# First-group setup reworked: L0 bias through TensorE, constants rehoused, expert loads spread out, L0 slices issued in pairs

A Trainium2 kernel in raw Bass, reviewed for correctness before it was run.

## The reference

~~~python
import numpy as np
import jax
import jax.numpy as jnp
def _softmax(x, axis=-1):
    return jax.nn.softmax(x, axis=axis)
def _gelu(x):
    return jax.nn.gelu(x, approximate=True)
def _silu(x):
    return jax.nn.silu(x)
def _sigmoid(x):
    return jax.nn.sigmoid(x)
def _layernorm(x, axis=-1, eps=1e-05):
    m = jnp.mean(x, axis=axis, keepdims=True)
    v = jnp.var(x, axis=axis, keepdims=True)
    return (x - m) / jnp.sqrt(v + eps)
def _scatter_add(tgt, idx, src, axis=0):
    return tgt.at[idx].add(src)
def _segment_sum(src, seg, n):
    return jax.ops.segment_sum(src, seg, n)
kernel_name = 'mk_cond_resid_d2_seqx_r2_81a4c7'
def setup_inputs(seed: int=0):
    np.random.seed(seed)
    _w = jnp.asarray
    def _rec_inputs():
        import jax
        import jax.numpy as jnp
        _rk = jax.random.key(seed)
        x = -0.0003929 + 0.9999 * jax.random.normal(jax.random.fold_in(_rk, 1), (64, 128, 512), jnp.float32)
        _lenS = 128 - jax.random.randint(jax.random.fold_in(_rk, 7), (64,), 0, max(1, 128 // 4) + 1, jnp.int32)
        _lenS2 = 128 - jax.random.randint(jax.random.fold_in(_rk, 8), (64,), 0, max(1, 128 // 4) + 1, jnp.int32)
        itok_B_0_63 = jax.random.randint(jax.random.fold_in(_rk, 11), (64,), 0, 64, jnp.int32)
        itok_B_0_15 = jax.random.randint(jax.random.fold_in(_rk, 12), (64,), 0, 16, jnp.int32)
        return (x, itok_B_0_63, itok_B_0_15)
    x, itok_B_0_63, itok_B_0_15 = _rec_inputs()
    def _L0_cond_setup():
        import jax, jax.numpy as jnp
        import numpy as np
        NUM_CATEGORIES = 64
        INPUT_DIM = 512
        HIDDEN_DIM = 512
        B = 128
        S = 64
        key = jax.random.key(seed)
        kx, kc, kw = jax.random.split(key, 3)
        x = jax.random.normal(kx, (B, S, INPUT_DIM), dtype=jnp.float32)
        cat_ids = jax.random.randint(kc, (B,), 0, NUM_CATEGORIES, dtype=jnp.int32)
        W = 0.02 * jax.random.normal(kw, (NUM_CATEGORIES, INPUT_DIM, HIDDEN_DIM), dtype=jnp.float32)
        b = jnp.zeros((NUM_CATEGORIES, HIDDEN_DIM), dtype=jnp.float32)
        return {'x': x, 'cat_ids': cat_ids, 'W': W, 'b': b}
    _L0_cond_all = _L0_cond_setup()
    _L0_cond_in = {k: v for k, v in _L0_cond_all.items() if k in ('W', 'b')}
    del _L0_cond_all
    def _L1_cond_setup():
        import jax, jax.numpy as jnp
        import numpy as np
        B, N, DIM = (32, 512, 512)
        HID = 2048
        PART = 128
        OUT = 512
        SHARED = OUT - PART
        E = 16
        key = jax.random.key(seed)
        ks = jax.random.split(key, 8)
        s = 0.02
        return {'x': jax.random.normal(ks[0], (B, N, DIM), dtype=jnp.float32), 'indices': jax.random.randint(ks[1], (B,), 0, E, dtype=jnp.int64), 'fc1_w': jax.random.normal(ks[2], (HID, DIM), dtype=jnp.float32) * s, 'fc1_b': jnp.zeros((HID,), dtype=jnp.float32), 'fc2_w': jax.random.normal(ks[3], (SHARED, HID), dtype=jnp.float32) * s, 'fc2_b': jnp.zeros((SHARED,), dtype=jnp.float32), 'experts_w': jax.random.normal(ks[4], (E, PART, HID), dtype=jnp.float32) * s, 'experts_b': jnp.zeros((E, PART), dtype=jnp.float32)}
    _L1_cond_all = _L1_cond_setup()
    _L1_cond_in = {k: v for k, v in _L1_cond_all.items() if k in ('fc1_w', 'fc1_b', 'fc2_w', 'fc2_b', 'experts_w', 'experts_b')}
    del _L1_cond_all
    return {'x': x, 'itok_B_0_63': itok_B_0_63, 'itok_B_0_15': itok_B_0_15, 'L0_cond_W': _L0_cond_in['W'], 'L0_cond_b': _L0_cond_in['b'], 'L1_cond_fc1_w': _L1_cond_in['fc1_w'], 'L1_cond_fc1_b': _L1_cond_in['fc1_b'], 'L1_cond_fc2_w': _L1_cond_in['fc2_w'], 'L1_cond_fc2_b': _L1_cond_in['fc2_b'], 'L1_cond_experts_w': _L1_cond_in['experts_w'], 'L1_cond_experts_b': _L1_cond_in['experts_b']}
def reference(x, itok_B_0_63, itok_B_0_15, L0_cond_W, L0_cond_b, L1_cond_fc1_w, L1_cond_fc1_b, L1_cond_fc2_w, L1_cond_fc2_b, L1_cond_experts_w, L1_cond_experts_b):
    import jax
    import jax.numpy as jnp
    def _L0_cond_ref(x, cat_ids, W, b):
        import jax, jax.numpy as jnp
        import numpy as np
        NUM_CATEGORIES = 64
        INPUT_DIM = 512
        HIDDEN_DIM = 512
        B = 128
        S = 64
        selected_W = W[cat_ids]
        selected_b = b[cat_ids]
        out = jnp.einsum('bsd,bdh->bsh', x, selected_W) + selected_b[:, None, :]
        return out
    def _L1_cond_ref(x, indices, fc1_w, fc1_b, fc2_w, fc2_b, experts_w, experts_b):
        import jax, jax.numpy as jnp
        import numpy as np
        B, N, DIM = (32, 512, 512)
        HID = 2048
        PART = 128
        OUT = 512
        SHARED = OUT - PART
        E = 16
        h = jax.nn.gelu(jnp.einsum('bnd,hd->bnh', x, fc1_w) + fc1_b, approximate=False)
        shared = jnp.einsum('bnh,sh->bns', h, fc2_w) + fc2_b
        We = experts_w[indices]
        be = experts_b[indices]
        expert_x = jnp.einsum('bnh,bph->bnp', h, We) + be[:, None, :]
        return jnp.concatenate([shared, expert_x], axis=-1)
    x = x + _L0_cond_ref(x, itok_B_0_63, L0_cond_W, L0_cond_b)
    x = x + _L1_cond_ref(x, itok_B_0_15, L1_cond_fc1_w, L1_cond_fc1_b, L1_cond_fc2_w, L1_cond_fc2_b, L1_cond_experts_w, L1_cond_experts_b)
    return x
_drawn_inputs = setup_inputs
def setup_inputs(seed=0):
    import zlib
    import numpy as np
    out = dict(_drawn_inputs(seed))
    spreads = {'L0_cond_b': (0.0, 0.1),
     'L1_cond_fc1_b': (0.0, 0.1),
     'L1_cond_fc2_b': (0.0, 0.1),
     'L1_cond_experts_b': (0.0, 0.1)}
    factors = {}
    for name, (base, spread) in spreads.items():
        noise = np.random.default_rng([zlib.crc32(name.encode()), seed]).standard_normal(out[name].shape)
        drawn = base * np.exp(spread * noise) if base else spread * noise
        out[name] = jnp.asarray(drawn.astype(out[name].dtype))
    for name, factor in factors.items():
        out[name] = (out[name] * factor).astype(out[name].dtype)
    return out
~~~

## The kernel before

This version passed the check below.

~~~python
import concourse.bass as bass
from concourse import mybir
from contextlib import ExitStack
F32 = mybir.dt.float32
F32R = mybir.dt.float32r
I32 = mybir.dt.int32
ALU = mybir.AluOpType
ACT = mybir.ActivationFunctionType
P = 128
DGE_SCRATCH = 1024
def build(nc, x, cat_ids, exp_ids, l0_w, l0_b, fc1_w, fc1_b, fc2_w, fc2_b, exp_w, exp_b, out):
    B, S, D = x.shape
    HID = fc1_w.shape[0]
    SHARED = fc2_w.shape[0]
    PART = exp_w.shape[1]
    assert S == P and PART == P and D == 4 * P and SHARED + PART == D
    GB = 4
    NG = B // GB
    KD = D // P
    NC = HID // P
    assert NC == GB * KD
    NS = SHARED // P
    NQ = HID // D
    QUAD = 4
    WSLOTS = 4
    PSLOTS = 3
    Q = 32
    NPREP = NC + NS * NQ
    ctx = ExitStack()
    with ctx:
        def sb(name, shape, dt=F32):
            return ctx.enter_context(nc.sbuf_tensor(name, shape, dt))
        def pb(name):
            return ctx.enter_context(nc.psum_tensor(name, [P, 512], F32))
        def sem(name):
            return ctx.enter_context(nc.semaphore(name))
        w1 = sb("w1", [P, 2, KD, HID], F32R)
        W2_SIZE = 2 * NC * SHARED
        RING_SIZE = 2 * 2 * (GB // 2) * (3 * P)
        w2e = sb("w2e", [P, W2_SIZE + RING_SIZE], F32R)
        w2 = w2e[:, 0:W2_SIZE].rearrange("p (w c n) -> p w c n", w=2, c=NC)
        ring = w2e[:, W2_SIZE:].rearrange("p (s w q v n) -> p s w q v n", s=2, w=2, q=GB // 2, v=3)
        b1 = sb("b1", [P, NC])
        b2_all = sb("b2_all", [P, SHARED])
        ident = sb("ident", [P, P])
        cats = sb("cats", [1, B], I32)
        exps = sb("exps", [1, B], I32)
        w_raw = sb("w_raw", [P, WSLOTS, D])
        w_split = sb("w_split", [P, 2, 2, D], F32R)
        x_raw = sb("x_raw", [P, D])
        x_blocks = sb("x_blocks", [P, D])
        x_whole_t = sb("x_whole_t", [P, D])
        x_t = sb("x_t", [P, 2, KD, S], F32R)
        b0_all = sb("b0_all", [P, D])
        y = sb("y", [P, GB, D])
        y_t = sb("y_t", [P, 2, KD, GB, S], F32R)
        prep_raw = sb("prep_raw", [P, 2, D])
        g_raw = sb("g_raw", [P, 2, GB * S])
        h = sb("h", [P, 2, 2, GB * S], F32R)
        e_blocks = sb("e_blocks", [P, 2, GB, QUAD * P])
        e_whole = sb("e_whole", [P, GB * P])
        b1_rows = e_blocks[0:NC, 1, 0, 0:P]
        be_all = sb("be_all", [P, GB, PART])
        resid = sb("resid", [P, GB, D])
        ps_out = [pb(f"ps_out{b}") for b in range(GB)]
        ps_h = pb("ps_h")
        ps_y = pb("ps_y")
        ps_e = pb("ps_e")
        ps_t = pb("ps_t")
        consts_in = sem("consts_in")
        cats_in = sem("cats_in")
        exps_in = sem("exps_in")
        prep_in = [sem(f"prep_in{i}") for i in range(PSLOTS)]
        w_in = [sem(f"w_in{i}") for i in range(WSLOTS)]
        x_blocks_in = sem("x_blocks_in")
        x_in = sem("x_in")
        first_x_in = [sem(f"first_x_in{b}") for b in range(GB)]
        b0_in = sem("b0_in")
        be_in = sem("be_in")
        e_in = [sem(f"e_in{i}") for i in range(2)]
        out_stored = sem("out_stored")
        ident_zeroed = sem("ident_zeroed")
        ident_ready = sem("ident_ready")
        xb_ready = sem("xb_ready")
        resid_ready = sem("resid_ready")
        b1_turned = sem("b1_turned")
        prep_turned = sem("prep_turned")
        x_turned = sem("x_turned")
        y_turned = sem("y_turned")
        e_turned = sem("e_turned")
        l0_done = sem("l0_done")
        fc1_done = sem("fc1_done")
        fc2_done = sem("fc2_done")
        b1_ready = sem("b1_ready")
        prep_hi = sem("prep_hi")
        w_hi = sem("w_hi")
        x_hi = sem("x_hi")
        y_hi = sem("y_hi")
        e_hi = sem("e_hi")
        gelu_done = sem("gelu_done")
        prep_lo = sem("prep_lo")
        w_lo = sem("w_lo")
        x_lo = sem("x_lo")
        y_lo = sem("y_lo")
        e_lo = sem("e_lo")
        h_hi = sem("h_hi")
        h_lo = sem("h_lo")
        last_ready = sem("last_ready")
        y_ready = sem("y_ready")
        out_ready = sem("out_ready")
        def after(eng, s, value):
            if not (isinstance(value, int) and value <= 0):
                eng.wait_ge(s, value)
        def first(G):
            return isinstance(G, int) and G == 0
        def fc2_tiles(q):
            return [("fc2", NS - 1, q)] + [("fc2", n, q) for n in range(NS - 1)]
        PREP = ([("fc1", m) for m in range(2)] + fc2_tiles(0) + [("fc1", m) for m in range(2, 6)] + fc2_tiles(1)
                + [("fc1", m) for m in range(6, 10)] + fc2_tiles(2) + [("fc1", m) for m in range(10, 14)]
                + fc2_tiles(3) + [("fc1", m) for m in range(14, NC)])
        PREP_FIRST = 5
        PREP_RATE = 2
        assert len(PREP) == NPREP and NPREP - PREP_FIRST <= PREP_RATE * NC
        def prep_beside(j):
            return range(PSLOTS) if j == 0 else [t for t in range(PSLOTS, PREP_FIRST) if j == 2 + KD * (t - PSLOTS + 1)]
        def prep_in_step(g, c, n):
            t = PREP_FIRST + PREP_RATE * c + n
            return t if first(g) and t < NPREP else None
        def prep_count(*tile):
            return PREP.index(tile) + 1
        def prep_bank(t):
            return ps_out[t % GB] if t < PREP_FIRST else ps_t
        def prep_slot(t):
            return t % PSLOTS if t < PREP_FIRST else t % 2
        def prep_tile(t):
            return g_raw[:, 1, :] if prep_slot(t) == 2 else prep_raw[:, prep_slot(t), :]
        def prep_earlier(t):
            return [u for u in range(t) if prep_slot(u) == prep_slot(t)]
        def prep_later(u):
            return [t for t in range(PSLOTS, NPREP) if max(prep_earlier(t)) == u]
        def prep_dst(t, half):
            if PREP[t][0] == "fc1":
                m = PREP[t][1]
                return w1[:, half, :, m * P:(m + 1) * P]
            _, n, q = PREP[t]
            return w2[:, half, 4 * q:4 * q + 4, n * P:(n + 1) * P]
        def hidden_rows(c):
            return (c % QUAD) * (NC // QUAD) + c // QUAD
        def prep_src(t):
            if PREP[t][0] == "fc1":
                m = hidden_rows(PREP[t][1])
                return fc1_w[m * P:(m + 1) * P, :]
            _, n, q = PREP[t]
            return fc2_w[n * P:(n + 1) * P, :].rearrange("p (k u h) -> u p k h", k=QUAD, h=P)[q]
        def experts_of(slot, half):
            return ring[:, slot, half, :, 0:3:2, :]
        def fc2_columns(c, slot, half, b):
            shared = (half * NC + c) * SHARED
            second = W2_SIZE + ((slot * 2 + half) * (GB // 2) + b // 2) * 3 * P + (b % 2) * P
            return bass.AP(w2e, shared, [[W2_SIZE + RING_SIZE, P], [second - shared, 2], [1, 2 * P]])
        def experts_arrived(g, quad):
            return 16 * GB * (P // Q) * (g * (NC // QUAD // 2) + quad // 2 + 1)
        def h_bank(c):
            return ps_h if c % 2 else ps_e
        def x_whole(G):
            return four(ps_t if first(G) else x_whole_t)
        def x_halves(G, b):
            return h[:, 1, :, :].rearrange("p w (k s) -> p w k s", k=KD) if first(G) and b % 2 else x_t
        def l0_bank(G, b):
            return ps_h if first(G) and b % 2 else ps_y
        def y_bank(G, b):
            if first(G):
                return ps_y if b == GB - 1 else ps_e
            return ps_e if b % 2 else ps_t
        def four(bank):
            return bank[:, :].rearrange("p (k n) -> p k n", k=4)
        def groups(eng, body):
            body(0, True)
            with eng.Fori(1, NG - 1) as g:
                body(g, True)
            body(NG - 1, False)
        block = ctx.enter_context(nc.Block())
        def load_prep(eng, t):
            if t is None:
                return
            after(eng, prep_turned, max(prep_earlier(t), default=-1) + 1)
            dst = prep_tile(t) if PREP[t][0] == "fc1" else prep_tile(t).rearrange("p (k h) -> p k h", k=QUAD)
            eng.dma_start(dst, prep_src(t)).then_inc(prep_in[prep_slot(t)], 16)
        @block.sync
        def _(sp):
            def index(table, position, count):
                return sp.value_load(table[0:1, bass.ds(position, 1)], min_val=0, max_val=count - 1)
            def load_x(G, b):
                after(sp, y_ready, G * GB + b)
                sp.dma_start(x_raw[:, :], x[bass.ds(G * GB + b, 1), :, :].rearrange("o s d -> (o s) d"))\
                  .then_inc(x_in, 16)
            def load_first_x(b):
                sp.dma_start(resid[:, b, :], x[b, :, :]).then_inc(first_x_in[b], 16)
            def load_x_blocks(G, b):
                after(sp, x_turned, G * GB + b)
                for i in range(P // Q):
                    src = x[bass.ds(G * GB + b, 1), :, :].rearrange("o (j q) (k i r) -> i q k (o j) r", q=Q, k=KD, r=Q)[i]
                    sp.dma_start(x_blocks[i * Q:(i + 1) * Q, :].rearrange("q (k j r) -> q k j r", k=KD, r=Q), src)\
                      .then_inc(x_blocks_in, 16)
            def load_l0(G, b, k):
                if k == 0:
                    load_l0.cat = index(cats, G * GB + b, l0_w.shape[0])
                    if not first(G):
                        load_x_blocks(G, b)
                after(sp, w_lo, G * NC + b * KD + k - WSLOTS + 1)
                sp.dma_start(w_raw[:, k, :], l0_w[bass.ds(load_l0.cat, 1), k * P:(k + 1) * P, :]
                             .rearrange("o d n -> (o d) n")).then_inc(w_in[k], 16)
                if k == 0:
                    after(sp, xb_ready, G * GB + b)
                    sp.dma_start(b0_all[:, :], l0_b[bass.ds(load_l0.cat, 1), :].to_broadcast([P, D]))\
                      .then_inc(b0_in, 16)
                if k == 2 and not first(G):
                    load_x(G, b)
            def load_experts(g, quad, idx, batches):
                after(sp, e_turned, g * NC + QUAD * (quad - 1))
                if first(g) and quad == 1:
                    sp.wait_ge(b1_turned, 1)
                for b in batches:
                    for i in range(P // Q):
                        src = exp_w[bass.ds(idx[b], 1), :, :]\
                            .rearrange("o (j q) (c u i r) -> u i q c (o j) r", q=Q, c=QUAD, i=P // Q, r=Q)[quad, i]
                        sp.dma_start(e_blocks[i * Q:(i + 1) * Q, quad % 2, b, :]
                                     .rearrange("q (c j r) -> q c j r", c=QUAD, r=Q), src).then_inc(e_in[quad % 2], 16)
            def load_expert_bias(g, idx):
                after(sp, resid_ready, g * GB)
                for b in range(GB):
                    sp.dma_start(be_all[:, b, :], exp_b[bass.ds(idx[b], 1), :].to_broadcast([P, PART]))\
                      .then_inc(be_in, 16)
            def store(g):
                for b in range(GB):
                    after(sp, out_ready, g * GB + b + 1)
                    sp.dma_start(out[bass.ds(g * GB + b, 1), :, :].rearrange("o s d -> (o s) d"), resid[:, b, :])\
                      .then_inc(out_stored, 16)
            sp.dma_start(cats[:, :], cat_ids.rearrange("(o n) -> o n", o=1)).then_inc(cats_in, 16)
            load_first_x(0)
            sp.wait_ge(cats_in, 16)
            first_experts = []
            for j in range(NC):
                load_l0(0, j // KD, j % KD)
                if j % KD == KD - 2 and j // KD + 1 < GB:
                    load_first_x(j // KD + 1)
                if j == KD:
                    sp.wait_ge(exps_in, 16)
                if KD <= j < KD + GB:
                    first_experts.append(index(exps, j - KD, exp_w.shape[0]))
                if j == 1:
                    sp.dma_start(exps[:, :], exp_ids.rearrange("(o n) -> o n", o=1)).then_inc(exps_in, 16)
                    sp.dma_start(b1_rows, fc1_b.rearrange("(c p) -> c p", p=P)).then_inc(consts_in, 16)
                    sp.dma_start(b2_all[:, :], fc2_b.rearrange("(o n) -> o n", o=1).to_broadcast([P, SHARED]))\
                      .then_inc(consts_in, 16)
            load_l0(1, 0, 0)
            load_experts(0, 0, first_experts, range(GB))
            load_expert_bias(0, first_experts)
            def body(g, more):
                idx = first_experts if first(g) else [index(exps, g * GB + b, exp_w.shape[0]) for b in range(GB)]
                for c in range(NC):
                    if c % QUAD in (1, 2):
                        batches = range(2) if c % QUAD == 1 else range(2, GB)
                        if c + QUAD < NC:
                            load_experts(g, c // QUAD + 1, idx, batches)
                        elif more:
                            if c % QUAD == 1:
                                next_idx = [index(exps, (g + 1) * GB + b, exp_w.shape[0]) for b in range(GB)]
                            load_experts(g + 1, 0, next_idx, batches)
                    if more and c == NC - 1:
                        load_expert_bias(g + 1, next_idx)
                    if c == WSLOTS and not first(g):
                        store(g - 1)
                    if more and not (first(g) and c == 0):
                        load_l0(g + 1, c // KD, c % KD)
                if not more:
                    store(g)
            groups(sp, body)
            sp.wait_ge(out_stored, 16 * B)
        @block.gpsimd
        def _(pool):
            nc.gpsimd.memset(ident[:, :], 0.0).then_inc(ident_zeroed, 1)
            pool.wait_ge(ident_zeroed, 1)
            nc.gpsimd.affine_select(out=ident[:, :], in_=ident[:, :], compare_op=ALU.not_equal, fill=1.0,
                                    base=0, pattern=[[-1, P]], channel_multiplier=1).then_inc(ident_ready, 1)
            def add_b0(G, b):
                if first(G):
                    pool.wait_ge(first_x_in[b], 16)
                    after(pool, y_ready, b)
                    source = resid[:, b, :]
                else:
                    after(pool, x_in, 16 * ((G - 1) * GB + b + 1))
                    source = x_raw[:, :]
                after(pool, b0_in, 16 * (G * GB + b + 1))
                nc.gpsimd.tensor_tensor(x_raw[:, :], source, b0_all[:, :], ALU.add).then_inc(xb_ready, 1)
            def add_out_bias(G, b):
                after(pool, y_turned, G * GB + b + 1)
                after(pool, out_stored, G * GB * 16)
                if first(G) and b == 0:
                    pool.wait_ge(x_turned, GB)
                if b == 0:
                    after(pool, be_in, (G + 1) * GB * 16)
                nc.gpsimd.tensor_tensor(resid[:, b, 0:SHARED], y[:, b, 0:SHARED], b2_all[:, :], ALU.add)
                nc.gpsimd.tensor_tensor(resid[:, b, SHARED:D], y[:, b, SHARED:D], be_all[:, b, :], ALU.add)\
                    .then_inc(resid_ready, 1)
            for b in range(GB):
                add_b0(0, b)
            pool.wait_ge(consts_in, 16 * 2)
            def body(g, more):
                for step, b in (("x", 0), ("y", 0), ("x", 1), ("y", 1), ("y", 2), ("y", 3), ("x", 2), ("x", 3)):
                    if step == "y":
                        add_out_bias(g, b)
                    elif more:
                        add_b0(g + 1, b)
            groups(pool, body)
        @block.scalar
        def _(act):
            def w_high(G, j):
                after(act, w_in[j % WSLOTS], 16 * (G * (NC // WSLOTS) + j // WSLOTS + 1))
                after(act, l0_done, G * NC + j - 1)
                nc.scalar.copy(w_split[:, j % 2, 0, :], w_raw[:, j % WSLOTS, :]).then_inc(w_hi, 1)
            def x_high(G, b):
                after(act, x_turned, G * GB + b + 1)
                after(act, l0_done, G * NC + (b - 1 if first(G) else b) * KD)
                nc.scalar.copy(x_halves(G, b)[:, 0, :, :], x_whole(G)).then_inc(x_hi, 1)
            def y_high(G, b):
                after(act, y_turned, G * GB + b + 1)
                nc.scalar.copy(y_t[:, 0, :, b, :], four(y_bank(G, b))).then_inc(y_hi, 1)
            def e_high(g, c):
                after(act, e_turned, g * NC + c + 1)
                after(act, fc2_done, (g * NC + c - 1) * GB)
                nc.scalar.copy(experts_of(c % 2, 0), e_whole[:, :].rearrange("p (q v n) -> p q v n", q=GB // 2, v=2))\
                    .then_inc(e_hi, 1)
            def prep_high(t):
                if t is None:
                    return
                act.wait_ge(prep_turned, t + 1)
                nc.scalar.copy(prep_dst(t, 0), four(prep_bank(t))).then_inc(prep_hi, 1)
                for u in prep_later(t):
                    load_prep(act, u)
            def gelu(g, c):
                after(act, fc1_done, g * NC + c + 1)
                after(act, h_lo, g * NC + c - 1)
                nc.scalar.activation(g_raw[:, c % 2, :], h_bank(c)[:, :], ACT.Gelu, bias=b1[:, hidden_rows(c):hidden_rows(c) + 1])\
                    .then_inc(gelu_done, 1)
            for t in range(PSLOTS):
                load_prep(act, t)
            act.wait_ge(ident_ready, 1)
            nc.scalar.activation(g_raw[:, 0, 0:1], ident[:, 0:1], ACT.Gelu)
            for j in range(NC):
                if j > 0 and j + 1 < NC:
                    w_high(0, j + 1)
                if j % KD == 1 and j > KD:
                    y_high(0, j // KD - 1)
                if j % KD == KD - 1 and j + 1 < NC:
                    x_high(0, j // KD + 1)
                for t in prep_beside(j):
                    if t == PSLOTS - 1:
                        x_high(0, 0)
                        w_high(0, 0)
                        w_high(0, 1)
                    prep_high(t)
                if j == 2:
                    act.wait_ge(b1_turned, 1)
                    nc.scalar.copy(b1[:, :], ps_e[:, 0:NC]).then_inc(b1_ready, 1)
            y_high(0, GB - 1)
            act.wait_ge(b1_ready, 1)
            def body(g, more):
                for c in range(NC):
                    if more:
                        w_high(g + 1, c)
                        if c % KD == 0:
                            x_high(g + 1, c // KD)
                    e_high(g, c)
                    gelu(g, c)
                    for n in range(PREP_RATE):
                        prep_high(prep_in_step(g, c, n))
                if more:
                    for b in range(GB):
                        y_high(g + 1, b)
            groups(act, body)
        @block.vector
        def _(dve):
            def minus(dst, whole, high):
                return nc.vector.tensor_tensor(dst, whole, high.bitcast(F32), ALU.subtract)
            def prep_low(t):
                if t is None:
                    return
                dve.wait_ge(prep_hi, t + 1)
                minus(prep_dst(t, 1), four(prep_bank(t)), prep_dst(t, 0)).then_inc(prep_lo, 1)
            def w_low(G, j):
                after(dve, w_hi, G * NC + j + 1)
                minus(w_split[:, j % 2, 1, :], w_raw[:, j % WSLOTS, :], w_split[:, j % 2, 0, :]).then_inc(w_lo, 1)
            def turn_x(G, b):
                after(dve, x_blocks_in, 16 * (P // Q) * ((G - 1) * GB + b + 1))
                after(dve, x_lo, G * GB + b)
                nc.vector.transpose(x_whole_t[:, :], x_blocks[:, :]).then_inc(x_turned, 1)
            def x_low(G, b):
                after(dve, x_hi, G * GB + b + 1)
                minus(x_halves(G, b)[:, 1, :, :], x_whole(G), x_halves(G, b)[:, 0, :, :]).then_inc(x_lo, 1)
            def y_low(G, b):
                after(dve, y_hi, G * GB + b + 1)
                minus(y_t[:, 1, :, b, :], four(y_bank(G, b)), y_t[:, 0, :, b, :]).then_inc(y_lo, 1)
            def y_sum(G, b):
                after(dve, l0_done, G * NC + (b + 1) * KD)
                after(dve, xb_ready, G * GB + b + 1)
                after(dve, resid_ready, (G - 1) * GB + b + 1)
                nc.vector.tensor_tensor(y[:, b, :], l0_bank(G, b)[:, :], x_raw[:, :], ALU.add).then_inc(y_ready, 1)
            def turn_e(g, c):
                if c % QUAD == 0:
                    quad = c // QUAD
                    after(dve, e_in[quad % 2], experts_arrived(g, quad))
                after(dve, e_lo, g * NC + c)
                off = (c % QUAD) * P
                nc.vector.transpose(e_whole[:, :], e_blocks[:, (c // QUAD) % 2, :, off:off + P]).then_inc(e_turned, 1)
            def e_low(g, c):
                after(dve, e_hi, g * NC + c + 1)
                minus(experts_of(c % 2, 1), e_whole[:, :].rearrange("p (q v n) -> p q v n", q=GB // 2, v=2),
                      experts_of(c % 2, 0)).then_inc(e_lo, 1)
            def copy_last(g, c):
                after(dve, fc2_done, (g * NC + c - 1) * GB)
                if first(g) and c % 4 == 0:
                    dve.wait_ge(prep_lo, prep_count("fc2", NS - 1, c // 4))
                nc.vector.tensor_copy(ring[:, c % 2, :, :, 1, :],
                                      w2[:, :, c, SHARED - P:].unsqueeze(2).to_broadcast([P, 2, GB // 2, P]))\
                    .then_inc(last_ready, 1)
            def h_high(g, c):
                after(dve, gelu_done, g * NC + c + 1)
                after(dve, fc2_done, (g * NC + c - 1) * GB)
                nc.vector.tensor_copy(h[:, c % 2, 0, :], g_raw[:, c % 2, :]).then_inc(h_hi, 1)
            def h_low(g, c):
                after(dve, h_hi, g * NC + c + 1)
                minus(h[:, c % 2, 1, :], g_raw[:, c % 2, :], h[:, c % 2, 0, :]).then_inc(h_lo, 1)
            def result(g, b):
                after(dve, fc2_done, (g * NC + NC - 1) * GB + b + 1)
                after(dve, resid_ready, g * GB + b + 1)
                moves = [(0, 0, D)] if b % 2 else [(0, 0, 2 * P), (2 * P, 3 * P, P), (3 * P, 2 * P, P)]
                for at, bank_at, n in moves:
                    last = nc.vector.tensor_tensor(resid[:, b, at:at + n], ps_out[b][:, bank_at:bank_at + n],
                                                   resid[:, b, at:at + n], ALU.add)
                last.then_inc(out_ready, 1)
            for j in range(NC):
                if j > 0 and j + 1 < NC:
                    w_low(0, j + 1)
                if j % KD == 1 and j > KD:
                    y_low(0, j // KD - 1)
                if j % KD == KD - 1 and j + 1 < NC:
                    x_low(0, j // KD + 1)
                for t in prep_beside(j):
                    if t == PSLOTS - 1:
                        x_low(0, 0)
                        w_low(0, 0)
                        w_low(0, 1)
                    prep_low(t)
                if j % KD == KD - 1:
                    y_sum(0, j // KD)
            y_low(0, GB - 1)
            turn_e(0, 0)
            def body(g, more):
                for c in range(NC):
                    if more:
                        if c == 0:
                            turn_x(g + 1, 0)
                        w_low(g + 1, c)
                        if c % KD == 0:
                            x_low(g + 1, c // KD)
                    if c == 1 and not first(g):
                        result(g - 1, 2)
                        result(g - 1, 3)
                    copy_last(g, c)
                    e_low(g, c)
                    if c + 1 < NC:
                        turn_e(g, c + 1)
                    elif more:
                        turn_e(g + 1, 0)
                    if c == 0 and not first(g):
                        result(g - 1, 0)
                        result(g - 1, 1)
                    h_high(g, c)
                    prep_low(prep_in_step(g, c, 0))
                    if more and c % KD == KD - 1:
                        y_sum(g + 1, c // KD)
                    h_low(g, c)
                    prep_low(prep_in_step(g, c, 1))
                    if more and c % KD == KD - 2 and c + 2 < NC:
                        turn_x(g + 1, c // KD + 1)
                if more:
                    for b in range(GB):
                        y_low(g + 1, b)
            groups(dve, body)
            for b in range(GB):
                result(NG - 1, b)
        @block.tensor
        def _(pe):
            def turn(bank, tiles):
                for n, tile in enumerate(tiles):
                    last = nc.tensor.transpose(bank[:, n * P:(n + 1) * P], tile, ident[:, :])
                return last
            def turn_x(b):
                pe.wait_ge(first_x_in[b], 16)
                after(pe, x_lo, b)
                turn(ps_t, [resid[:, b, k * P:(k + 1) * P] for k in range(KD)]).then_inc(x_turned, 1)
            def turn_y(G, b):
                after(pe, y_ready, G * GB + b + 1)
                if first(G):
                    if b == 0:
                        pe.wait_ge(b1_ready, 1)
                    after(pe, y_lo, b)
                elif b == 0:
                    if first(G - 1):
                        pe.wait_ge(prep_lo, NPREP)
                elif b == 1:
                    after(pe, gelu_done, G * NC - 1)
                else:
                    after(pe, y_lo, G * GB + b - 1)
                turn(y_bank(G, b), [y[:, b, k * P:(k + 1) * P] for k in range(KD)])\
                    .then_inc(y_turned, 1)
            def turn_prep(t):
                if t is None:
                    return
                pe.wait_ge(prep_in[prep_slot(t)], 16 * (len(prep_earlier(t)) + 1))
                if t < PREP_FIRST:
                    after(pe, prep_lo, t - 3)
                else:
                    pe.wait_ge(prep_lo, t)
                    pe.wait_ge(x_lo, GB)
                turn(prep_bank(t), [prep_tile(t)[:, n * P:(n + 1) * P] for n in range(4)]).then_inc(prep_turned, 1)
            def l0_slice(G, j):
                b, k = j // KD, j % KD
                if k == 0:
                    after(pe, x_lo, G * GB + b + 1)
                    after(pe, y_ready, G * GB + (b - 1 if first(G) else b))
                after(pe, w_lo, G * NC + j + 1)
                for n, (a, w) in enumerate(((0, 0), (0, 1), (1, 0))):
                    last = nc.tensor.matmul(l0_bank(G, b)[:, :], x_halves(G, b)[:, a, k, :], w_split[:, j % 2, w, :],
                                            start=(k == 0 and n == 0), stop=(k == KD - 1 and n == 2))
                last.then_inc(l0_done, 1)
            def fc1(g, c):
                if c == 0:
                    after(pe, y_lo, (g + 1) * GB)
                if first(g):
                    pe.wait_ge(prep_lo, prep_count("fc1", c))
                after(pe, gelu_done, g * NC + c - 1)
                for k in range(KD):
                    for n, (a, w) in enumerate(((0, 0), (1, 0), (0, 1))):
                        last = nc.tensor.matmul(h_bank(c)[:, :], w1[:, w, k, c * P:(c + 1) * P],
                                                y_t[:, a, k, :, :].rearrange("p b s -> p (b s)"),
                                                start=(k == 0 and n == 0), stop=(k == KD - 1 and n == 2))
                last.then_inc(fc1_done, 1)
            def fc2(g, c):
                after(pe, h_lo, g * NC + c + 1)
                after(pe, e_lo, g * NC + c + 1)
                after(pe, last_ready, g * NC + c + 1)
                if first(g) and c % 4 == 0:
                    pe.wait_ge(prep_lo, prep_count("fc2", NS - 2, c // 4))
                for b in range(GB):
                    if c == 0:
                        after(pe, out_ready, (g - 1) * GB + b + 1)
                    for n, (a, w) in enumerate(((0, 0), (0, 1), (1, 0))):
                        last = nc.tensor.matmul(ps_out[b][:, :], h[:, c % 2, a, b * S:(b + 1) * S],
                                                fc2_columns(c, c % 2, w, b),
                                                start=(c == 0 and n == 0), stop=(c == NC - 1 and n == 2))
                    last.then_inc(fc2_done, 1)
            pe.wait_ge(ident_ready, 1)
            for j in range(NC):
                for t in prep_beside(j):
                    if t == PSLOTS - 1:
                        turn_x(0)
                    turn_prep(t)
                l0_slice(0, j)
                if j % KD == KD - 2 and j // KD + 1 < GB:
                    turn_x(j // KD + 1)
                if j % KD == 0 and j > 0:
                    turn_y(0, j // KD - 1)
                if j == 2:
                    pe.wait_ge(consts_in, 16 * 2)
                    nc.tensor.transpose(ps_e[:, 0:NC], b1_rows, ident[0:NC, 0:NC]).then_inc(b1_turned, 1)
            turn_y(0, GB - 1)
            def body(g, more):
                for c in range(NC):
                    fc1(g, c)
                    turn_prep(prep_in_step(g, c, 0))
                    if c == NC - 1:
                        if more:
                            l0_slice(g + 1, c)
                            turn_y(g + 1, 0)
                            turn_y(g + 1, 1)
                        fc2(g, c - 1)
                        if more:
                            turn_y(g + 1, 2)
                            turn_y(g + 1, 3)
                    else:
                        if c >= 1:
                            fc2(g, c - 1)
                        turn_prep(prep_in_step(g, c, 1))
                        if more:
                            l0_slice(g + 1, c)
                fc2(g, NC - 1)
            groups(pe, body)
_INS = ["x", "itok_B_0_63", "itok_B_0_15", "L0_cond_W", "L0_cond_b", "L1_cond_fc1_w", "L1_cond_fc1_b",
        "L1_cond_fc2_w", "L1_cond_fc2_b", "L1_cond_experts_w", "L1_cond_experts_b"]
def kernel(**inputs):
    import numpy as np
    import concourse.bacc as bacc
    from concourse.bass_utils import run_bass_kernel_spmd
    nc = bacc.Bacc("TRN2", target_bir_lowering=False, num_devices=1, dynamic_dma_scratch_size=DGE_SCRATCH)
    arrays, args = {}, []
    for name in _INS:
        a = np.ascontiguousarray(inputs[name])
        arrays[f"in_{name}"] = a
        args.append(nc.dram_tensor(f"in_{name}", a.shape, mybir.dt.from_np(a.dtype), kind="ExternalInput").ap())
    result = nc.dram_tensor("out_0", arrays["in_x"].shape, F32, kind="ExternalOutput").ap()
    build(nc, *args, result)
    r = run_bass_kernel_spmd(nc, [arrays], core_ids=[0])
    return r.results[0]["out_0"]
~~~

## The change

The change shortens the first group's start. The L0 bias is added by a K=1 fp32 matmul of ones against a bias row inside the L0 accumulation, so the GpSimd adds and the broadcast bias loads leave that path, and the residual is read straight from `resid`. The first expert blocks are requested one by one beside the L0 weight loads, `fc2_b` is loaded later, and `fc1_b` is staged in the now idle `x_raw`. In the steady state TensorE issues two L0 slices together on odd steps.

~~~diff
--- before.py
+++ after.py
@@ -58,30 +58,35 @@
         g_raw = sb("g_raw", [P, 2, GB * S])
         h = sb("h", [P, 2, 2, GB * S], F32R)
         e_blocks = sb("e_blocks", [P, 2, GB, QUAD * P])
         e_whole = sb("e_whole", [P, GB * P])
-        b1_rows = e_blocks[0:NC, 1, 0, 0:P]
+        b1_rows = x_raw[0:NC, 0:P]
+        b0_rows = e_blocks[0:1, 1, :, :]
+        ones = g_raw[0:1, 0, P:2 * P]
         be_all = sb("be_all", [P, GB, PART])
         resid = sb("resid", [P, GB, D])
         ps_out = [pb(f"ps_out{b}") for b in range(GB)]
         ps_h = pb("ps_h")
         ps_y = pb("ps_y")
         ps_e = pb("ps_e")
         ps_t = pb("ps_t")
-        consts_in = sem("consts_in")
+        b1_in = sem("b1_in")
+        b2_in = sem("b2_in")
         cats_in = sem("cats_in")
         exps_in = sem("exps_in")
         prep_in = [sem(f"prep_in{i}") for i in range(PSLOTS)]
         w_in = [sem(f"w_in{i}") for i in range(WSLOTS)]
         x_blocks_in = sem("x_blocks_in")
         x_in = sem("x_in")
         first_x_in = [sem(f"first_x_in{b}") for b in range(GB)]
         b0_in = sem("b0_in")
+        b0_rows_in = sem("b0_rows_in")
         be_in = sem("be_in")
         e_in = [sem(f"e_in{i}") for i in range(2)]
         out_stored = sem("out_stored")
         ident_zeroed = sem("ident_zeroed")
         ident_ready = sem("ident_ready")
+        ones_ready = sem("ones_ready")
         xb_ready = sem("xb_ready")
         resid_ready = sem("resid_ready")
         b1_turned = sem("b1_turned")
         prep_turned = sem("prep_turned")
@@ -209,20 +214,22 @@
                         load_x_blocks(G, b)
                 after(sp, w_lo, G * NC + b * KD + k - WSLOTS + 1)
                 sp.dma_start(w_raw[:, k, :], l0_w[bass.ds(load_l0.cat, 1), k * P:(k + 1) * P, :]
                              .rearrange("o d n -> (o d) n")).then_inc(w_in[k], 16)
-                if k == 0:
-                    after(sp, xb_ready, G * GB + b)
+                if k == 0 and first(G):
+                    sp.dma_start(b0_rows[:, b, :], l0_b[bass.ds(load_l0.cat, 1), :]).then_inc(b0_rows_in, 16)
+                elif k == 0:
+                    after(sp, xb_ready, (G - 1) * GB + b)
                     sp.dma_start(b0_all[:, :], l0_b[bass.ds(load_l0.cat, 1), :].to_broadcast([P, D]))\
                       .then_inc(b0_in, 16)
                 if k == 2 and not first(G):
                     load_x(G, b)
-            def load_experts(g, quad, idx, batches):
+            def load_experts(g, quad, idx, batches, blocks=range(P // Q)):
                 after(sp, e_turned, g * NC + QUAD * (quad - 1))
                 if first(g) and quad == 1:
-                    sp.wait_ge(b1_turned, 1)
+                    sp.wait_ge(l0_done, NC)
                 for b in batches:
-                    for i in range(P // Q):
+                    for i in blocks:
                         src = exp_w[bass.ds(idx[b], 1), :, :]\
                             .rearrange("o (j q) (c u i r) -> u i q c (o j) r", q=Q, c=QUAD, i=P // Q, r=Q)[quad, i]
                         sp.dma_start(e_blocks[i * Q:(i + 1) * Q, quad % 2, b, :]
                                      .rearrange("q (c j r) -> q c j r", c=QUAD, r=Q), src).then_inc(e_in[quad % 2], 16)
@@ -243,19 +250,22 @@
             for j in range(NC):
                 load_l0(0, j // KD, j % KD)
                 if j % KD == KD - 2 and j // KD + 1 < GB:
                     load_first_x(j // KD + 1)
-                if j == KD:
+                if j == 2:
                     sp.wait_ge(exps_in, 16)
-                if KD <= j < KD + GB:
-                    first_experts.append(index(exps, j - KD, exp_w.shape[0]))
+                if j >= 2 and j % 2 == 0 and j // 2 <= GB:
+                    first_experts.append(index(exps, j // 2 - 1, exp_w.shape[0]))
+                if j >= 2:
+                    for n in range(2) if j >= NC - 2 else range(1):
+                        n += j - 2 + max(j - (NC - 2), 0)
+                        load_experts(0, 0, first_experts, [n // (P // Q)], [n % (P // Q)])
                 if j == 1:
                     sp.dma_start(exps[:, :], exp_ids.rearrange("(o n) -> o n", o=1)).then_inc(exps_in, 16)
-                    sp.dma_start(b1_rows, fc1_b.rearrange("(c p) -> c p", p=P)).then_inc(consts_in, 16)
-                    sp.dma_start(b2_all[:, :], fc2_b.rearrange("(o n) -> o n", o=1).to_broadcast([P, SHARED]))\
-                      .then_inc(consts_in, 16)
+                    sp.dma_start(b1_rows, fc1_b.rearrange("(c p) -> c p", p=P)).then_inc(b1_in, 16)
             load_l0(1, 0, 0)
-            load_experts(0, 0, first_experts, range(GB))
+            sp.dma_start(b2_all[:, :], fc2_b.rearrange("(o n) -> o n", o=1).to_broadcast([P, SHARED]))\
+              .then_inc(b2_in, 16)
             load_expert_bias(0, first_experts)
             def body(g, more):
                 idx = first_experts if first(g) else [index(exps, g * GB + b, exp_w.shape[0]) for b in range(GB)]
                 for c in range(NC):
@@ -283,17 +293,11 @@
             pool.wait_ge(ident_zeroed, 1)
             nc.gpsimd.affine_select(out=ident[:, :], in_=ident[:, :], compare_op=ALU.not_equal, fill=1.0,
                                     base=0, pattern=[[-1, P]], channel_multiplier=1).then_inc(ident_ready, 1)
             def add_b0(G, b):
-                if first(G):
-                    pool.wait_ge(first_x_in[b], 16)
-                    after(pool, y_ready, b)
-                    source = resid[:, b, :]
-                else:
-                    after(pool, x_in, 16 * ((G - 1) * GB + b + 1))
-                    source = x_raw[:, :]
-                after(pool, b0_in, 16 * (G * GB + b + 1))
-                nc.gpsimd.tensor_tensor(x_raw[:, :], source, b0_all[:, :], ALU.add).then_inc(xb_ready, 1)
+                after(pool, x_in, 16 * ((G - 1) * GB + b + 1))
+                after(pool, b0_in, 16 * ((G - 1) * GB + b + 1))
+                nc.gpsimd.tensor_tensor(x_raw[:, :], x_raw[:, :], b0_all[:, :], ALU.add).then_inc(xb_ready, 1)
             def add_out_bias(G, b):
                 after(pool, y_turned, G * GB + b + 1)
                 after(pool, out_stored, G * GB * 16)
                 if first(G) and b == 0:
@@ -302,11 +306,10 @@
                     after(pool, be_in, (G + 1) * GB * 16)
                 nc.gpsimd.tensor_tensor(resid[:, b, 0:SHARED], y[:, b, 0:SHARED], b2_all[:, :], ALU.add)
                 nc.gpsimd.tensor_tensor(resid[:, b, SHARED:D], y[:, b, SHARED:D], be_all[:, b, :], ALU.add)\
                     .then_inc(resid_ready, 1)
-            for b in range(GB):
-                add_b0(0, b)
-            pool.wait_ge(consts_in, 16 * 2)
+            nc.gpsimd.memset(ones, 1.0).then_inc(ones_ready, 1)
+            pool.wait_ge(b2_in, 16)
             def body(g, more):
                 for step, b in (("x", 0), ("y", 0), ("x", 1), ("y", 1), ("y", 2), ("y", 3), ("x", 2), ("x", 3)):
                     if step == "y":
                         add_out_bias(g, b)
@@ -402,11 +405,13 @@
                 after(dve, y_hi, G * GB + b + 1)
                 minus(y_t[:, 1, :, b, :], four(y_bank(G, b)), y_t[:, 0, :, b, :]).then_inc(y_lo, 1)
             def y_sum(G, b):
                 after(dve, l0_done, G * NC + (b + 1) * KD)
-                after(dve, xb_ready, G * GB + b + 1)
+                if not first(G):
+                    after(dve, xb_ready, (G - 1) * GB + b + 1)
                 after(dve, resid_ready, (G - 1) * GB + b + 1)
-                nc.vector.tensor_tensor(y[:, b, :], l0_bank(G, b)[:, :], x_raw[:, :], ALU.add).then_inc(y_ready, 1)
+                nc.vector.tensor_tensor(y[:, b, :], l0_bank(G, b)[:, :], resid[:, b, :] if first(G) else x_raw[:, :], ALU.add)\
+                    .then_inc(y_ready, 1)
             def turn_e(g, c):
                 if c % QUAD == 0:
                     quad = c // QUAD
                     after(dve, e_in[quad % 2], experts_arrived(g, quad))
@@ -530,8 +535,12 @@
                 if k == 0:
                     after(pe, x_lo, G * GB + b + 1)
                     after(pe, y_ready, G * GB + (b - 1 if first(G) else b))
                 after(pe, w_lo, G * NC + j + 1)
+                if first(G) and k == KD - 1:
+                    pe.wait_ge(ones_ready, 1)
+                    pe.wait_ge(b0_rows_in, 16 * (b + 1))
+                    nc.tensor.matmul(l0_bank(G, b)[:, :], ones, b0_rows[:, b, :], start=False, stop=False)
                 for n, (a, w) in enumerate(((0, 0), (0, 1), (1, 0))):
                     last = nc.tensor.matmul(l0_bank(G, b)[:, :], x_halves(G, b)[:, a, k, :], w_split[:, j % 2, w, :],
                                             start=(k == 0 and n == 0), stop=(k == KD - 1 and n == 2))
                 last.then_inc(l0_done, 1)
@@ -572,17 +581,18 @@
                     turn_x(j // KD + 1)
                 if j % KD == 0 and j > 0:
                     turn_y(0, j // KD - 1)
                 if j == 2:
-                    pe.wait_ge(consts_in, 16 * 2)
+                    pe.wait_ge(b1_in, 16)
                     nc.tensor.transpose(ps_e[:, 0:NC], b1_rows, ident[0:NC, 0:NC]).then_inc(b1_turned, 1)
             turn_y(0, GB - 1)
             def body(g, more):
                 for c in range(NC):
                     fc1(g, c)
                     turn_prep(prep_in_step(g, c, 0))
                     if c == NC - 1:
                         if more:
+                            l0_slice(g + 1, c - 1)
                             l0_slice(g + 1, c)
                             turn_y(g + 1, 0)
                             turn_y(g + 1, 1)
                         fc2(g, c - 1)
@@ -592,9 +602,10 @@
                     else:
                         if c >= 1:
                             fc2(g, c - 1)
                         turn_prep(prep_in_step(g, c, 1))
-                        if more:
+                        if more and c % 2:
+                            l0_slice(g + 1, c - 1)
                             l0_slice(g + 1, c)
                 fc2(g, NC - 1)
             groups(pe, body)
 _INS = ["x", "itok_B_0_63", "itok_B_0_15", "L0_cond_W", "L0_cond_b", "L1_cond_fc1_w", "L1_cond_fc1_b",
~~~

## The check

The check is the build for the chip, then a run in the instruction-level simulator with its race detector on. The run must end, and the outputs must be finite and agree with the reference within bounds. The ways it can end:

A. it passes
B. a data race: two accesses to the same memory (SBUF, PSUM or DRAM) that nothing orders, a PSUM bank conflict among them
C. a semaphore race: a wait that different increments can meet, or an increment or clear that is not ordered with a wait and can change what the wait sees
D. deadlock or hang: instructions wait on each other for ever, whether the build finds the cycle, the simulator stops, or the run times out
E. NaN or inf turns up in an output or on the way
F. wrong values: finite, but they differ from the reference by more than the check allows
G. a read of memory that was never written or still holds another tile's data, or an access out of bounds
H. the build refuses the kernel: no space, an operand or instruction that the hardware rules do not allow, or a check of the builder such as low-precision accumulation
I. the chip stops the program with an error

## The review, before the run

**Paired L0 slices.** `w_high(G, j)` needs slice j-2 finished. For even c that slice now runs in TensorE step c-1, after `fc1(c-1)`, `fc2(c-2)` and both `turn_prep` calls.
- These need only ScalarE and VectorE work of steps up to c-1, for example `gelu(c-3)`, `h_lo(c-2)` and `w_lo(c-2)`.
- `y_sum` at c%4==3 waits for slice c, which is still in step c. The `prep_low` that the second `turn_prep` needs comes before `y_sum` on VectorE.
- Step 15 issues slices 14 and 15 before `turn_y`. No cycle found.

**Rebased counts.** `xb_ready` and `b0_in` now start at group 1. The waits in `load_l0`, `add_b0` and `y_sum` all use `(G - 1) * GB + b`, with +1 where needed. They agree, and `b0_all` still has one load in flight.

**`b1_rows` in `x_raw`.** It is written under `b1_in` and read by the transpose at j==2. It is overwritten by `load_x(1, 0)` after `y_ready >= 4`, which follows `l0_done >= 16` and so the transpose. Safe.

**`ones` in `g_raw[0:1, 0, P:2 * P]`.** The Gelu warm-up touches only column 0. `gelu(0,0)` waits for `fc1_done`, which follows every bias matmul. `ones_ready` covers the memset. Safe.

**`b0_rows` in `e_blocks` slot 1.** Quad 1 overwrites it after `sp.wait_ge(l0_done, NC)`, past the last bias matmul. Quad 0 uses slot 0. Safe for reuse.

**`resid` in `y_sum(0, b)`.** TensorE waited for `first_x_in[b]` before the slices that give `l0_done`. `add_out_bias` overwrites it only after `y_turned`. Safe.

**Expert blocks.** n runs 0..11 over j=2..13, then 12,13 and 14,15, giving 16 DMAs and `e_in[0]` = 256 as `experts_arrived(0,0)` asks. The four indices are loaded at j=2,4,6,8, before their use at j=2,6,10,14.

**Matmul form.** Operands are fp32 [1,128] and [1,512], both on partition 0. It accumulates with `start=False` after the k=0 start and before the stop. Shape, flags and numerics are right.

**`b0_rows_in`: least trust.** Four DMAs, one per batch, increment this single semaphore by 16. TensorE waits for partial totals: `pe.wait_ge(b0_rows_in, 16 * (b + 1))`, that is 16, 32, 48 and 64.
- For the wait at 16 to prove that row 0 landed, the row 1 DMA must not be issued before that wait is met or SP is ordered after row 0's completion.
- Row 1 is issued in `load_l0(0, 1, 0)`, behind only `after(sp, w_lo, 1)`, `exps_in` and issue order. `w_lo >= 1` says that the first weight tile was split. It says nothing about row 0.
- TensorE reaches the wait at slice 3. Even row 2 needs only `w_lo >= 5`, which follows `l0_done >= 3`, slices 0..2, still before that wait.
- Increments of row 1 can therefore meet the wait meant for row 0.

The Trainium skill's DMA page, "DMA: Bandwidth & Descriptors", states that completion is not FIFO per issuing engine and that two in-flight DMAs sharing a semaphore can satisfy an earlier wait. Being on the SP queue does not help.

The other semaphores avoid this. `first_x_in` has one per batch, and `w_in` and `prep_in` one per slot, reloaded only after the reader signals. `e_in` and `be_in` are waited on for full totals, and `b0_in` has one DMA outstanding. `b0_rows_in` is the exception. It needs four semaphores or a wait for 64.

In timed simulation row 0 probably lands long before slice 3, so values would look right. The race detector judges order, not timing. The open question is whether it treats DMAs of one queue as completing in order.

Chances: A 25%, B 7%, C 59%, D 3%, E 1%, F 2%, G 1%, H 2%, I 0%.

Forecast: C

## The result

The version failed with a semaphore race.

~~~text
SemaphoreRace: PE (I-3961) waits for semaphore $118 b0_rows_in >= 16, which can be met by SP (I-73) (incremented it to 16) and also by SP (I-131) (incremented it to 32): on hardware the wait may pass after either.
~~~

## The repair

A later version passed the same check. Against the failing version:

~~~diff
--- before.py
+++ after.py
@@ -79,7 +79,7 @@
         x_in = sem("x_in")
         first_x_in = [sem(f"first_x_in{b}") for b in range(GB)]
         b0_in = sem("b0_in")
-        b0_rows_in = sem("b0_rows_in")
+        b0_rows_in = [sem(f"b0_rows_in{b}") for b in range(GB)]
         be_in = sem("be_in")
         e_in = [sem(f"e_in{i}") for i in range(2)]
         out_stored = sem("out_stored")
@@ -216,7 +216,7 @@
                 sp.dma_start(w_raw[:, k, :], l0_w[bass.ds(load_l0.cat, 1), k * P:(k + 1) * P, :]
                              .rearrange("o d n -> (o d) n")).then_inc(w_in[k], 16)
                 if k == 0 and first(G):
-                    sp.dma_start(b0_rows[:, b, :], l0_b[bass.ds(load_l0.cat, 1), :]).then_inc(b0_rows_in, 16)
+                    sp.dma_start(b0_rows[:, b, :], l0_b[bass.ds(load_l0.cat, 1), :]).then_inc(b0_rows_in[b], 16)
                 elif k == 0:
                     after(sp, xb_ready, (G - 1) * GB + b)
                     sp.dma_start(b0_all[:, :], l0_b[bass.ds(load_l0.cat, 1), :].to_broadcast([P, D]))\
@@ -538,7 +538,7 @@
                 after(pe, w_lo, G * NC + j + 1)
                 if first(G) and k == KD - 1:
                     pe.wait_ge(ones_ready, 1)
-                    pe.wait_ge(b0_rows_in, 16 * (b + 1))
+                    pe.wait_ge(b0_rows_in[b], 16)
                     nc.tensor.matmul(l0_bank(G, b)[:, :], ones, b0_rows[:, b, :], start=False, stop=False)
                 for n, (a, w) in enumerate(((0, 0), (0, 1), (1, 0))):
                     last = nc.tensor.matmul(l0_bank(G, b)[:, :], x_halves(G, b)[:, a, k, :], w_split[:, j % 2, w, :],
~~~

## Why

**The fault.** In the first group the change loads four bias rows, one per batch, and every load increments one semaphore:

`sp.dma_start(b0_rows[:, b, :], l0_b[bass.ds(load_l0.cat, 1), :]).then_inc(b0_rows_in, 16)`

TensorE consumes them one at a time with a running total:

`pe.wait_ge(b0_rows_in, 16 * (b + 1))`

A wait for 16 proves that row 0 landed only if no other row's increment can arrive before that wait is met, or if SP is ordered after row 0's completion before it issues the next row. Nothing in the kernel ensures that.

**The order of events.** Row 0 is issued in `load_l0(0, 0, 0)` at j=0, and row 1 in `load_l0(0, 1, 0)` at j=4. Before row 1, SP passes `after(sp, w_lo, G * NC + b * KD + k - WSLOTS + 1)`, which is 0 + 4 + 0 - 4 + 1 = 1. It also waits for `exps_in` at j=2. The `e_turned` wait for quad 0 has a target of -4 and is skipped.

`w_lo >= 1` says only that the first weight tile was split, which happens before slice 0. TensorE first waits on `b0_rows_in` in slice 3, where k is KD - 1. So row 1 can already be in flight when TensorE stands at the wait for 16.

Only b=0 gives a target of 16, so this is the wait in the message. The increments to 16 and to 32 are the first and second row loads. The checker says that either can meet the wait. Issue on the same SP queue did not count as an order.

The later partial waits have the same weakness, although the message names only the first. Row 2 (j=8) needs `w_lo >= 5`, which follows `l0_done >= 3`, before slice 3 is done. Row 3 (j=12) needs `w_lo >= 9`, which follows `l0_done >= 7`, before the waits for 32 in slice 7 and for 48 in slice 11. Only the wait for 64 is a full total.

**What the change removed.** The old code also used running totals, on `b0_in`: `after(pool, b0_in, 16 * (G * GB + b + 1))`. There each load stood behind `after(sp, xb_ready, G * GB + b)`, and `xb_ready` rises only after the add that waited for the previous load. One load was in flight at a time. With four separate rows the buffer no longer needed that gate, but the shared semaphore still did.

**The repair.** All three hunks belong to the cure, and the diff contains nothing else. `b0_rows_in` becomes a list of four, each load increments `b0_rows_in[b]`, and TensorE waits for `b0_rows_in[b]` to reach 16. Each semaphore now receives exactly one completion of 16, so reaching 16 can only mean that this row landed.

This is a real cure: every bias-row wait now names its own transfer, and the loads stay as early as before. The version with it passed the whole check. So the ones-row matmul, the rehoused `b1_rows` and `ones`, the spread expert loads and the paired slices did not have to change.

**What stays open.** The run stopped at the race, so it does not show whether the failing version's values would have been right in the simulator.

## On a chip

It likely does no harm on a chip: before the bias matmul of slice 3 TensorE also waits for `w_lo >= 4`, which follows a weight load that SP issued after row 0 and that runs on all 16 engines, so `b0_rows[:, 0, :]` has landed by then. This rests on the Trainium skill's page "DMA: Bandwidth & Descriptors", which says that an HWDGE completion arrives as separate increments from up to 16 engines, and that each engine's increment lands only after every earlier write from that engine. Row 0 is also issued well before slice 3 needs it.

## The review in hindsight

The forecast was right, and the deciding step was asking what holds back row 1: "`w_lo >= 1` says that the first weight tile was split. It says nothing about row 0." The review then compared several sibling semaphores and singled out the one with partial totals and several loads outstanding. Its open question, whether DMAs of one queue count as ordered, is answered by the message for the increments of these two loads: they do not.

One real flaw is in the remedy: "It needs four semaphores or a wait for 64." The second choice, put where the present wait stands, would hang (not run). In code order TensorE reaches slice 3's wait with `l0_done` at 3. Row 3's load stands at j=12 on SP behind `w_lo >= 9`; that split needs `w_high(0, 8)`, which waits for `l0_done >= 7`. TensorE would wait for a load that needs slices 3 to 6 first. A full-total wait in that place would first need row 3's load moved ahead of the gates that depend on slice 3 and later ones.

## What to carry to other kernels

When several DMAs increment one semaphore and the consumer waits for partial totals, find what stops the next DMA from being issued before the previous wait is met or the issuing engine is ordered after the earlier DMA's completion; issue order on one queue is not enough. When a single reused buffer becomes one slot per trip, the gate that protected the buffer may also have protected the semaphore count, so removing it calls for one semaphore per outstanding transfer. A wait for the full total is another choice; check that no further load can increment the semaphore before the counted loads have completed, and that the last counted load does not depend on work placed after that wait.
